# A change to a kernel

A Trainium2 kernel in raw Bass. Each change is traced through the code before it is run; then its result is given, and at the end why.

## The inputs

From the reference program:

~~~python
kernel_name = 'mk_cond_seq_d4_seqx_r4_b946c6'
~~~

The reference program's inputs, by name, type and shape:

~~~text
x: float32 [4, 512, 256]
cond_1024: float32 [4, 256]
L0_cond_norm1_w: float32 [256]
L0_cond_film1_w: float32 [256, 512]
L0_cond_film1_b: float32 [512]
L0_cond_q_w: float32 [256, 256]
L0_cond_q_b: float32 [256]
L0_cond_k_w: float32 [256, 256]
L0_cond_k_b: float32 [256]
L0_cond_v_w: float32 [256, 256]
L0_cond_v_b: float32 [256]
L0_cond_proj_w: float32 [256, 256]
L0_cond_proj_b: float32 [256]
L0_cond_norm2_w: float32 [256]
L0_cond_film2_w: float32 [256, 512]
L0_cond_film2_b: float32 [512]
L0_cond_mlp_w1: float32 [256, 1024]
L0_cond_mlp_b1: float32 [1024]
L0_cond_mlp_w2: float32 [1024, 256]
L0_cond_mlp_b2: float32 [256]
L1_cond_mat_qkv_w: float32 [768, 256]
L1_cond_q_bias: float32 [256]
L1_cond_v_bias: float32 [256]
L1_cond_scale_mul: float32 [1, 16, 1, 1]
L1_cond_proj_w: float32 [256, 256]
L1_cond_proj_b: float32 [256]
L1_cond_ada_w: float32 [1536, 256]
L1_cond_ada_b: float32 [1536]
L1_cond_fc1_w: float32 [1024, 256]
L1_cond_fc1_b: float32 [1024]
L1_cond_fc2_w: float32 [256, 1024]
L1_cond_fc2_b: float32 [256]
L2_cond_Wqkv: float32 [256, 768]
L2_cond_bqkv: float32 [768]
L2_cond_Wproj: float32 [256, 256]
L2_cond_bproj: float32 [256]
L2_cond_W1: float32 [256, 1024]
L2_cond_b1: float32 [1024]
L2_cond_W2: float32 [1024, 256]
L2_cond_b2: float32 [256]
L2_cond_Wt: float32 [256, 1536]
L2_cond_bt: float32 [1536]
L2_cond_g1: float32 [256]
L2_cond_be1: float32 [256]
L2_cond_g2: float32 [256]
L2_cond_be2: float32 [256]
L3_cond_ln_g: float32 [256]
L3_cond_ln_b: float32 [256]
L3_cond_Wg: float32 [256, 256]
L3_cond_bg: float32 [256]
L3_cond_Wb: float32 [256, 256]
L3_cond_bb: float32 [256]
L3_cond_Wqkv: float32 [768, 256]
L3_cond_bqkv: float32 [768]
L3_cond_Wp: float32 [256, 256]
L3_cond_bp: float32 [256]
L3_cond_W1: float32 [1024, 256]
L3_cond_b1: float32 [1024]
L3_cond_W2: float32 [256, 1024]
L3_cond_b2: float32 [256]
~~~

## The kernel

This version passes the check below. Parts that the changes do not touch are left out, as marked.

~~~python
from contextlib import ExitStack
import concourse.bass as bass
from concourse import mybir
F32 = mybir.dt.float32
F32R = mybir.dt.float32r
ALU = mybir.AluOpType
ACT = mybir.ActivationFunctionType
AX_X = mybir.AxisListType.X
LAYERS, BATCH, TOK, DIM, HID = 4, 4, 512, 256, 1024
HEADS, HD = 16, 16
P = 128
CH = DIM // P
TT = TOK // P
MT = HID // P
UNITS = HEADS // 4
JOBS = LAYERS * BATCH
TICKS = UNITS * TT
LEAD = 6
RING = 4
SBANKS = 3
PROBS = 8
BLK = 64
KS = 3 * HD
EPS = (1e-6, 1e-6, 1e-5, 1e-5)
SCALE = (DIM ** -0.5, 1.0, HD ** -0.5, 1.0)
C_Q, C_K, C_V, C_B1, C_MB, C_G, C_BE, N_COL = 0, 2, 4, 6, 14, 22, 26, 30
R_PB, R_FB, R_LB, POST_ROWS = 0, DIM, 2 * DIM, 3 * DIM
GATE_ROWS = 2 * DIM
LAYER_ROWS = POST_ROWS + GATE_ROWS
R_QK, R_SM, HEAD_ROWS = 0, 2 * DIM, 2 * DIM + HEADS
def layer(j):
    return j // BATCH
def batch(j):
    return j % BATCH
def multi(j):
    return layer(j) > 0
def prep(j):
    at = {t: [] for t in range(TICKS)}
    if j >= JOBS:
        return at
    at[0] += [("hT1", j, c) for c in range(CH)]
    if layer(j) == 1:
        at[2] += [("qktok", j, 0), ("qktok", j, 1)]
        at[3] += [("qkss", j, 0), ("qktok", j, 2), ("qkss", j, 1)]
        at[4] += [("qktok", j, 3), ("qkss", j, 2)]
        at[5] += [("qkss", j, 3), ("qkroot", j, 0), ("v", j, 0)]
        at[6] += [("qkrs", j, 0), ("v", j, 1), ("qknorm", j, 0), ("qknorm", j, 1)]
        at[7] += [("qknorm", j, 2), ("qknorm", j, 3)] + [(x, j, i) for i in range(2) for x in "qk"]
        at[7] += [("stack", UNITS * j, 0)]
    else:
        at[2] += [("q", j, 0)]
        at[3] += [("k", j, 0)]
        at[4] += [("q", j, 1)]
        at[5] += [("k", j, 1)]
        at[6] += [("v", j, 0), ("stack", UNITS * j, 0)]
        at[7] += [("v", j, 1)]
    at[9] += [("stack", UNITS * j + 1, 0)]
    at[12] += [("stack", UNITS * j + 2, 0)]
    return at
def post(j):
    at = {t: [] for t in range(TICKS)}
    if multi(j):
        at[1] += [("oT1", j, c) for c in range(TT)]
        at[2] += [("oT2", j, c) for c in range(CH)]
        at[3] += [("proj", j, 0)]
        at[4] += [("proj", j, 1)]
        at[5] += [("stat2", j, 0)]
        at[6] += [("norm2", j, 0)]
    if layer(j) < LAYERS - 1:
        at[7] += [("hT2", j, c) for c in range(CH)]
        for m, t in enumerate((8, 8, 9, 9, 10, 10, 11, 11)):
            at[t] += [("fc1", j, m)]
        at[10] += [("gelu", j, 0)]
        at[12] += [("gelu", j, 1)]
        for t in range(TT):
            at[12 + t] += [("fc2", j, t)]
    else:
        for t in range(TT):
            at[7 + t] += [("final", j, t)]
    return at
def spread(main, rest):
    out, n = [], 0
    for i, step in enumerate(main):
        out.append(step)
        upto = len(rest) * (i + 1) // len(main)
        out += rest[n:upto]
        n = upto
    return out + rest[n:]
def single_window(w):
    j, n = w - 1, w + 1
    hT2, fc1, fc2 = [], [], []
    if j >= 0:
        hT2 = [("hT2", j, c) for c in range(CH)]
        fc1 = [("fc1", j, m) for m in range(MT)]
        fc2 = [("fc2", j, t) for t in range(TT)]
    steps = hT2[:1] + [("scores0", w, 0)] + hT2[1:] + [("scores0", w, 1)] + fc1[:1]
    steps += [("soft0", w, 0), ("scores0", w, 2)] + fc1[1:2] + [("soft0", w, 1), ("scores0", w, 3)] + fc1[2:3]
    steps += [("soft0", w, 2)] + [("hT1", n, c) for c in range(CH)] + fc1[3:4] + [("soft0", w, 3)]
    if j >= 0:
# ... lines 100 to 106 left out
    stats = [("stat2", w, 0)]
    norms = [("norm2", w, 0)]
    if n + 1 <= BATCH + 1:
        stats += [("stat1", n + 1, 0)]
# ... lines 111 to 116 left out
    load = [("load_qkv", 1, i) for i in range(3)]
# ... lines 118 to 130 left out
    before, after = post(w - 1), prep(w + 1)
    plan, last = [], layer(w) == LAYERS - 1
# ... lines 133 to 186 left out
def mod_rows(l):
    return 2 if l < LAYERS - 1 else 1
# ... lines 189 to 210 left out
PLAN = plan_steps()
RINGED = ("hT1", "v", "qktok", "q", "k", "max", "shift", "oT1", "oT2", "proj", "hT2", "fc1",
          "fc2", "gate", "modrow", "mod", "pT0", "av0")
NTH, USE, USES = {}, {}, []
# ... lines 215 to 227 left out
PIECES = [s for s in PLAN if s[0].startswith("split")]
CUTS = [s for s in PLAN if s[0] in ("hT1", "hT2", "oT2", "av0")]
def nth(kind, a, i=0):
    return NTH[(kind, a, i)]
def use(kind, a, i=0):
    return USE[(kind, a, i)] + 1
def cond_blocks_kernel(nc, x, cond, cols, rows, wqkv, wp, w1, w2, wmod, wgate, out):
    x_v = x.rearrange("b (t p) d -> p b t d", p=P)
    out_v = out.rearrange("b (t p) d -> p b t d", p=P)
    with ExitStack() as ctx:
        def sb(name, shape, dt=F32):
            return ctx.enter_context(nc.sbuf_tensor(name, shape, dt))
        def sem(name):
            return ctx.enter_context(nc.semaphore(name))
        X = sb("X", [P, BATCH * TT, DIM])
        ident = sb("ident", [P, P])
        colv = sb("colv", [P, LAYERS, N_COL])
# ... lines 245 to 265 left out
        gates = sb("gates", [P, 2, 2 * DIM])
        tok1 = sb("tok1", [P, TT, DIM])
        tok2 = sb("tok2", [P, TT, DIM])
# ... lines 269 to 273 left out
        qk = sb("qk", [P, 4, TOK])
        sq = sb("sq", [P, TOK])
        mrow = sq[0:BATCH, :]
        qh = sb("qh", [P, 2, TOK], F32R)
        ql = sb("ql", [P, 2, TOK], F32R)
        kh = sb("kh", [P, 2, TOK], F32R)
        kl = sb("kl", [P, 2, TOK], F32R)
        SQ = [sb(f"SQ{i}", [P, 2, TOK], F32R) for i in range(4)]
        SK = [sb(f"SK{i}", [P, 2, TOK], F32R) for i in range(4)]
        VW = HEADS * (HD + 1)
        V = [sb(f"V{i}", [P, TT, VW + 16]) for i in range(2)]
# ... lines 285 to 295 left out
        ss = sb("ss", [P, TT, 2 * HEADS])
        rs = sb("rs", [P, TT, 2 * HEADS])
        rcp = sb("rcp", [P, 2, HEADS])
        nm0 = sb("nm0", [P, TT])
        nb0 = sb("nb0", [P, TT])
        sum0 = sb("sum0", [P, TT])
        rc0 = sb("rc0", [P, TT])
        ST = [ctx.enter_context(nc.psum_tensor(f"ST{i}", [P, TOK], F32)) for i in range(SBANKS)]
        AVB = ctx.enter_context(nc.psum_tensor("AVB", [P, TOK], F32))
        ring = [ctx.enter_context(nc.psum_tensor(f"ring{i}", [P, TOK], F32)) for i in range(RING)]
        def bank(kind, a, i=0):
            return ring[USE[(kind, a, i)] % RING]
        kinds = sorted({s[0] for s in PLAN if not s[0].startswith("load") and s[0] != "stack"})
        done = {k: sem("done_" + k) for k in kinds}
        pe_ring = sem("pe_ring")
        pe_scores = sem("pe_scores")
        pe_av = sem("pe_av")
        pe_s0 = sem("pe_s0")
        unit_out = sem("unit_out")
        hi_ready = sem("hi_ready")
        sq_ready = sem("sq_ready")
        var1, var2 = sem("var1"), sem("var2")
        hi_in = {k: sem("hi_" + k) for k in ("hT1", "hT2", "oT2", "av0")}
        w_hi = sem("w_hi")
        rstd1, rstd2 = sem("rstd1"), sem("rstd2")
# ... lines 321 to 323 left out
        y1, y2 = sem("y1"), sem("y2")
        stacked = [sem(f"stacked{i}") for i in range(4)]
        shifted = [sem(f"shifted{i}") for i in range(2)]
        x_in = [sem(f"x_in{b}") for b in range(BATCH)]
        cond_in, cols_in, rows_in = sem("cond_in"), sem("cols_in"), sem("rows_in")
        raw_in, in_w2 = sem("raw_in"), sem("in_w2")
        in_mod = [sem(f"in_mod{i}") for i in range(2)]
        in_gate, in_rowp, in_rowg = sem("in_gate"), sem("in_rowp"), sem("in_rowg")
        out_sem = sem("out_sem")
        dve_seq, act_seq, pool_seq = sem("dve_seq"), sem("act_seq"), sem("pool_seq")
        const_ready = sem("const_ready")
        cond_ready = sem("cond_ready")
        e_ready = sem("e_ready")
        clip_ready = sem("clip_ready")
        first_in = [sem(f"first_in{n}") for n in range(sum(s[1] == 0 for s in PIECES))]
        def STACK_IN(u):
            return 16 * 12 * ((u - UNITS * BATCH) // 4 + 1)
        def SHIFT_IN(u):
            return 16 * 2 * ((u - UNITS * BATCH) // 2 + 1)
        def slot_free(eng, u):
            if u - 4 >= UNITS * BATCH:
                eng.wait_ge(pe_scores, nth("scores", u - 4, 4 * TT - 1))
        def unit_job(u):
            return u // UNITS
        def wcond(l):
            return condS if l in (1, 2) else condT
        parts_of = {"split_qkv": (wqkv_h, wqkv_l), "split_wp": (wp_h, wp_l), "split_w1": (w1_h, w1_l)}
        def piece(kind, a, i):
            if a == 0:
                return gT[:, PIECES.index((kind, a, i)), :].rearrange("p (c n) -> p c n", c=CH)
            return raw[:, :, :]
        def whole(act, kind, a, i):
            n = CUTS.index((kind, a, i))
            if n >= 2:
                act.wait_ge(done[CUTS[n - 2][0]], nth(*CUTS[n - 2]))
            return full[:, n % 2, :]
        block = ctx.enter_context(nc.Block())
        @block.sync
        def _(sp):
            sp.dma_start(condT[:, :, :], cond.rearrange("(c p) b -> p c b", p=P)).then_inc(cond_in, 16)
            sp.dma_start(colv[:, :, :], cols).then_inc(cols_in, 16)
            sp.dma_start(X[:, 0:TT, :], x_v[:, 0]).then_inc(x_in[0], 16)
            for kind, a, i in PLAN:
# ... lines 367 to 397 left out
                elif kind == "load_gate":
# ... lines 399 to 405 left out
                    sp.dma_start(rowg[:, :], rows[r:r + GATE_ROWS].partition_broadcast(P)).then_inc(in_rowg, 16)
                elif kind == "stack":
                    j, g = divmod(a, UNITS)
                    sp.wait_ge(done["k"], nth("k", j, 1))
                    sp.wait_ge(done["q"], nth("q", j, 1))
                    slot_free(sp, a)
                    sp.wait_ge(const_ready, 1)
                    for stack, parts in ((SQ[a % 4], (qh, ql, qh)), (SK[a % 4], (kh, kh, kl))):
                        for r, part in enumerate(parts):
                            for par in range(2):
                                src = part[2 * HD * g + HD * par:2 * HD * g + HD * par + HD, :, :]
                                dst = stack[BLK * par + HD * r:BLK * par + HD * r + HD, :, :]
                                sp.dma_start(dst.bitcast(F32), src.bitcast(F32)).then_inc(stacked[a % 4], 16)
                elif kind == "shift":
                    sp.wait_ge(done["shift"], nth("shift", a))
                    for par in range(2):
                        d = SQ[a % 4][BLK * par + KS:BLK * par + KS + 1, :, :]
                        dst = bass.AP(d.tensor, d.offset, [[2 * TOK, 1], [P, 8], [1, P]]).bitcast(F32)
                        r = 32 * (a % 2) + 8 * par
                        s = cT[r:r + 8, :]
                        src = bass.AP(s.tensor, s.offset, [[P, 8], [P, 1], [1, P]]).bitcast(F32)
                        sp.dma_start(dst, s.bitcast(F32)).then_inc(shifted[a % 2], 16)
                elif kind == "final":
                    sp.wait_ge(done["final"], nth("final", a, i))
                    sp.dma_start(out_v[:, batch(a), i], tok2[:, i, :]).then_inc(out_sem, 16)
            sp.wait_ge(out_sem, 16 * BATCH * TT)
        @block.tensor
        def _(pe):
            def claim(kind, a, i):
                n = USE[(kind, a, i)]
                if n >= RING:
                    k, b, m = USES[n - RING]
                    pe.wait_ge({"proj": y1, "fc2": y2}.get(k, hi_in.get(k, done[k])), nth(k, b, m))
                return ring[n % RING]
            def product(out, stationary, moving, first, last):
                (sh, sl), (mh, ml) = stationary, moving
                pe.matmul(out, sh, mh, start=first, stop=False)
                pe.matmul(out, sh, ml, start=False, stop=False)
                return pe.matmul(out, sl, mh, start=False, stop=last)
            pe.wait_ge(const_ready, 1)
            for kind, a, i in PLAN:
                o = claim(kind, a, i) if kind in RINGED else None
                mm = None
                if kind in ("q", "k", "qktok", "v"):
                    pe.wait_ge(done["hT1"], nth("hT1", a, CH - 1))
                    pe.wait_ge(done["split_qkv"], nth("split_qkv", layer(a), 2))
                if kind == "modrow":
# ... lines 453 to 455 left out
                    for c in range(CH):
                        mm = pe.matmul(o[0:BATCH, :], wcond(a)[:, c, :], src[:, c, :],
                                       start=(c == 0), stop=(c == CH - 1))
                elif kind == "mod":
# ... lines 460 to 485 left out
                elif kind in ("q", "k"):
                    off = DIM * (kind == "k") + i * P
                    if layer(a) == 1:
                        pe.wait_ge(done["qknorm"], nth("qknorm", a, TT - 1))
                        for t in range(TT):
                            mm = pe.transpose(o[:, t * P:(t + 1) * P], qk[:, t, off:off + P], ident[:, :])
# ... lines 492 to 495 left out
                elif kind == "max":
                    if i == 0:
                        pe.wait_ge(stacked[a % 4], STACK_IN(a))
                    n, c = i % 4, i // 4
                    r = BLK * (n % 2)
# ... lines 501 to 505 left out
                elif kind == "scores":
# ... lines 507 to 509 left out
                    if t >= SBANKS:
                        pe.wait_ge(done["scores"], t + 1 - SBANKS)
                    else:
                        pe.wait_ge(exp0, BATCH * TT)
                    r = BLK * (n % 2)
                    mm = pe.matmul(ST[t % SBANKS][:, :], SK[a % 4][r:r + KS + 1, n // 2, c * P:(c + 1) * P],
                                   SQ[a % 4][r:r + KS + 1, n // 2, :], start=True, stop=True)
                    mm.then_inc(pe_scores, 1)
                    continue
                elif kind == "av":
                    j, g = divmod(a, UNITS)
# ... lines 521 to 525 left out
                    for n in range(4):
                        pe.wait_ge(done["scores"], 4 * t + n + 1)
                        h = 4 * g + n
                        mm = pe.matmul(AVB[32 * n:32 * n + 32, :], V[j % 2][:, i, (HD + 1) * h:(HD + 1) * h + 32],
                                       probs[:, (4 * t + n) % PROBS, :],
                                       start=(i == 0), stop=(i == TT - 1))
                    mm.then_inc(pe_av, 1)
                    continue
                elif kind == "scores0":
                    t = nth("scores0", a, i) - 1
                    if i == 0:
                        pe.wait_ge(done["q"], nth("q", a, 1))
                        pe.wait_ge(done["k"], nth("k", a, 1))
                    if t >= SBANKS:
                        pe.wait_ge(exp0, t + 1 - SBANKS)
                    for c in range(CH):
                        mm = pe.matmul(ST[t % SBANKS][:, :], qk[:, c, i * P:(i + 1) * P], qk[:, 2 + c, :],
                                       start=(c == 0), stop=(c == CH - 1))
                    mm.then_inc(pe_s0, 1)
                    continue
                elif kind == "pT0":
                    pe.wait_ge(done["soft0"], nth("soft0", a, i))
                    for t in range(TT):
                        mm = pe.transpose(o[:, t * P:(t + 1) * P], probs[:, i, t * P:(t + 1) * P], ident[:, :])
                elif kind == "av0":
                    pe.wait_ge(done["pT0"], nth("pT0", a, TT - 1))
                    pe.wait_ge(done["v"], nth("v", a, 1))
                    for t in range(TT):
                        mm = pe.matmul(o[:, :], V[a % 2][:, t, i * P:(i + 1) * P], oU[:, t, :],
                                       start=(t == 0), stop=(t == TT - 1))
                elif kind == "oT1":
                    pe.wait_ge(unit_out, UNITS * (a + 1 - BATCH))
                    for g in range(UNITS):
                        mm = pe.transpose(o[:, g * P:(g + 1) * P], oU[:, g, i * P:(i + 1) * P], ident[:, :])
                elif kind == "oT2":
                    pe.wait_ge(done["oT1"], nth("oT1", a, TT - 1))
                    for t in range(TT):
                        mm = pe.transpose(o[:, t * P:(t + 1) * P], tok2[:, t, i * P:(i + 1) * P], ident[:, :])
                elif kind == "proj":
                    if multi(a):
                        pe.wait_ge(done["oT2"], nth("oT2", a, CH - 1))
                    else:
# ... lines 568 to 588 left out
                if mm is not None:
                    mm.then_inc(pe_ring, 1)
        @block.scalar
        def _(act):
# ... lines 593 to 595 left out
            for kind, a, i in PLAN:
                if kind.startswith("split"):
# ... lines 598 to 601 left out
                    if a > 0:
                        last = {"split_qkv": ("v", a * BATCH - 1, 1), "split_wp": ("proj", a * BATCH - 1, 1),
                                "split_w1": ("fc1", a * BATCH - 1, MT - 1)}[kind]
                        act.wait_ge(pe_ring, use(*last))
                    act.activation(hi[:, :, DIM * i:DIM * (i + 1)], piece(kind, a, i), ACT.Copy).then_inc(w_hi, 1)
                elif kind == "headscale":
                    act.wait_ge(clip_ready, 1)
# ... lines 609 to 631 left out
                elif kind == "v":
                    act.wait_ge(pe_ring, use(kind, a, i))
                    if i == 0 and a >= 2:
                        if multi(a - 2):
                            act.wait_ge(pe_av, nth("av", UNITS * (a - 1) - 1, TT - 1))
                        else:
                            act.wait_ge(pe_ring, use("av0", a - 2, 1))
                    src = bank(kind, a, i)
                    if multi(a):
                        if layer(a) == 1 and batch(a) < 2 and i == 0:
                            act.wait_ge(done["vones"], batch(a) + 1)
                        for t in range(2):
                            dst = V[a % 2][:, 2 * i + t, 0:VW].rearrange("p (h e) -> p h e", e=HD + 1)[:, :, 0:HD]
                            ins = act.activation(dst, src[:, t * DIM:(t + 1) * DIM].rearrange("p (h d) -> p h d", d=HD),
                                                 ACT.Copy)
                        ins.then_inc(done["v"], 1)
                    else:
                        act.activation(V[a % 2][:, 2 * i:2 * i + 2, 0:DIM],
                                       src[:, :].rearrange("p (t d) -> p t d", t=2), ACT.Copy).then_inc(done["v"], 1)
                elif kind == "qkss":
                    t = nth(kind, a, i) - 1
                    act.wait_ge(done["qktok"], t + 1)
                    if t >= 1:
                        act.wait_ge(done["qkss"], t)
                    act.activation(sq[:, :], qk[:, i, :], ACT.Square).then_inc(sq_ready, 1)
                elif kind == "qkroot":
                    act.wait_ge(ss_ready, nth(kind, a))
                    act.activation(rs[:, :, :], ss[:, :, :], ACT.Sqrt).then_inc(done[kind], 1)
                elif kind in ("q", "k"):
                    l = layer(a)
                    act.wait_ge(pe_ring, use(kind, a, i))
                    col = (C_Q if kind == "q" else C_K) + i
                    if l == 0:
                        if a > 0:
                            act.wait_ge(pe_s0, nth("scores0", a - 1, TT - 1))
                        act.activation(qk[:, 2 * (kind == "k") + i, :], bank(kind, a, i)[:, :], ACT.Identity,
                                       bias=colv[:, l, col:col + 1]).then_inc(done[kind], 1)
                    else:
                        if a > BATCH:
                            for g in range(UNITS):
                                act.wait_ge(stacked[g], STACK_IN(UNITS * (a - 1) + g))
                        hi = qh if kind == "q" else kh
                        if l == 1:
                            act.activation(hi[:, i, :], bank(kind, a, i)[:, :], ACT.Copy).then_inc(hi_ready, 1)
                        else:
                            act.activation(hi[:, i, :], bank(kind, a, i)[:, :], ACT.Identity,
                                           bias=colv[:, l, col:col + 1]).then_inc(hi_ready, 1)
                elif kind == "scores":
                    n = nth("scores", a, i) - 1
                    act.wait_ge(pe_scores, n + 1)
                    if n >= PROBS:
                        act.wait_ge(pe_av, (n - PROBS) // 4 + 1)
                    elif n == 0:
                        act.wait_ge(pe_ring, use("pT0", BATCH - 1, TT - 1))
                    act.activation(probs[:, n % PROBS, :], ST[n % SBANKS][:, :], ACT.Exp,
                                   scale=SCALE[layer(unit_job(a))]).then_inc(done["scores"], 1)
                elif kind == "scores0":
                    t = nth("scores0", a, i) - 1
                    act.wait_ge(nb_ready, t + 1)
                    if t >= TT:
                        act.wait_ge(pe_ring, use("pT0", a - 1, i))
                        act.wait_ge(done["soft0"], nth("soft0", a - 1, i))
                    act.activation(probs[:, i, :], ST[t % SBANKS][:, :], ACT.Exp, bias=nb0[:, i:i + 1],
                                   scale=SCALE[0], accum_out=sum0[:, i:i + 1]).then_inc(exp0, 1)
                elif kind == "pT0":
# ... lines 697 to 699 left out
                    act.activation(oU[:, :, i * P:(i + 1) * P],
                                   bank(kind, a, i)[:, :].rearrange("p (k q) -> p k q", k=TT),
                                   ACT.Copy).then_inc(done[kind], 1)
                elif kind == "av0":
                    act.wait_ge(pe_ring, use(kind, a, i))
# ... lines 705 to 710 left out
                elif kind == "av" and i == TT - 1:
# ... lines 712 to 715 left out
                    if g == 0 and j == BATCH:
                        act.wait_ge(pe_ring, use("av0", j - 1, 1))
                    act.activation(oU[:, g, :], AVB[:, :], ACT.Copy).then_inc(unit_out, 1)
                elif kind == "oT2":
                    l = layer(a)
# ... lines 721 to 735 left out
        def _(dve):
            n_seq = [0]
            def link(ins):
                n_seq[0] += 1
                ins.then_inc(dve_seq, 1)
                dve.wait_ge(dve_seq, n_seq[0])
# ... lines 742 to 746 left out
            link(nc.vector.reciprocal(condE[:, :, :], condR[:, :, :]))
            nc.vector.tensor_tensor(condS[:, :, :], condT[:, :, :], condE[:, :, :], ALU.mult).then_inc(cond_ready, 1)
            dve.wait_ge(cols_in, 16)
            for kind, a, i in PLAN:
# ... lines 751 to 756 left out
                elif kind == "mod":
# ... lines 758 to 772 left out
                    link(nc.vector.tensor_tensor(sc, sc, be, ALU.mult))
                    nc.vector.tensor_tensor(modb[:, q, n:n + 2, :], sc, sh, ALU.add).then_inc(done["mod"], 1)
                elif kind == "fc1":
                    dve.wait_ge(pe_ring, use(kind, a, i))
# ... lines 777 to 782 left out
                    nc.vector.tensor_scalar(gT[:, i, :], bank(kind, a, i)[:, :], colv[:, layer(a), col:col + 1],
                                            None, ALU.add).then_inc(done[kind], 1)
                elif kind in ("hT1", "hT2", "oT2", "av0"):
                    dve.wait_ge(hi_in[kind], nth(kind, a, i))
# ... lines 787 to 792 left out
                elif kind == "gate":
# ... lines 794 to 798 left out
                    elif a - 2 >= BATCH:
                        dve.wait_ge(done["final"], nth("final", a - 2, TT - 1))
                    nc.vector.tensor_tensor(gates[:, a % 2, :], bank(kind, a)[:, :],
                                            rowg[:, :], ALU.add
                                            ).then_inc(done["gate"], 1)
                elif kind in ("stat1", "stat2"):
# ... lines 805 to 817 left out
                    if l == 0:
                        link(ins)
                        link(nc.vector.tensor_tensor(var[:, w, :], mv[:, w, :, 0], mv[:, w, :, 0], ALU.mult))
                        ins = nc.vector.tensor_tensor(var[:, w, :], var[:, w, :], mv[:, w, :, 1], ALU.add)
                    ins.then_inc(done[kind], 1)
                elif kind in ("norm1", "norm2"):
                    w = int(kind == "norm2")
                    l, b = layer(a), batch(a)
                    dst = tok2 if w else tok1
                    dve.wait_ge(rstd2 if w else rstd1, nth(kind, a))
                    if w:
                        if multi(a):
                            dve.wait_ge(pe_ring, use("oT2", a, CH - 1))
                        if a > 0 and not multi(a):
                            dve.wait_ge(pe_ring, use("hT2", a - 1, CH - 1))
                    elif a > 0:
                        dve.wait_ge(pe_ring, use("hT1", a - 1, CH - 1))
                    for t in range(TT):
                        if l == 0:
                            ins = nc.vector.tensor_scalar(dst[:, t, :], X[:, TT * b + t, :], rstd[:, w, t:t + 1],
                                                          None, ALU.mult)
                        else:
                            ins = nc.vector.tensor_scalar(dst[:, t, :], X[:, TT * b + t, :], mv[:, w, t, 0:1],
                                                          rstd[:, w, t:t + 1], ALU.subtract, ALU.mult)
                    ins.then_inc(done[kind], 1)
                elif kind == "qktok":
                    dve.wait_ge(pe_ring, use(kind, a, i))
                    if a == BATCH:
                        dve.wait_ge(pe_s0, nth("scores0", BATCH - 1, TT - 1))
                    else:
                        dve.wait_ge(pe_ring, use("k", a - 1, 1))
                    nc.vector.tensor_tensor(qk[:, i, :], bank(kind, a, i)[:, :], rowh[:, R_QK:R_QK + TOK],
                                            ALU.add).then_inc(done[kind], 1)
                elif kind == "qkss":
                    t = nth(kind, a, i) - 1
                    dve.wait_ge(sq_ready, t + 1)
                    if a > BATCH and i == 0:
                        dve.wait_ge(done["qkroot"], nth("qkroot", a - 1))
                    nc.vector.tensor_reduce(ss[:, i, :], sq[:, :].rearrange("p (h d) -> p h d", d=HD),
                                            AX_X, ALU.add).then_inc(done[kind], 1)
                elif kind == "qkroot":
                    dve.wait_ge(done["qkss"], nth("qkss", a, TT - 1))
                    nc.vector.tensor_scalar(ss[:, :, :], ss[:, :, :], 1e-24, None, ALU.max).then_inc(ss_ready, 1)
                elif kind == "qkrs":
                    dve.wait_ge(done["qkroot"], nth("qkroot", a))
                    link(nc.vector.reciprocal(rs[:, :, :], rs[:, :, :]))
                    dve.wait_ge(done["headscale"], 1)
                    nc.vector.tensor_tensor(rs[:, :, 0:HEADS], rs[:, :, 0:HEADS],
                                            smrow[:, :].unsqueeze(1).to_broadcast([P, TT, HEADS]), ALU.mult
                                            ).then_inc(done[kind], 1)
                elif kind == "qknorm":
                    dve.wait_ge(done["qkrs"], nth("qkrs", a))
                    r = rs[:, i, :].unsqueeze(2).to_broadcast([P, 2 * HEADS, HD])
                    v = qk[:, i, :].rearrange("p (h d) -> p h d", d=HD)
                    nc.vector.tensor_tensor(v, v, r, ALU.mult).then_inc(done[kind], 1)
                elif kind in ("q", "k"):
                    if not multi(a):
                        continue
                    l = layer(a)
                    col = (C_Q if kind == "q" else C_K) + i
                    hi, lo = (qh, ql) if kind == "q" else (kh, kl)
                    dve.wait_ge(hi_ready, (nth(kind, a, i) - nth(kind, BATCH, 0)) * 2 + 1 + (kind == "k"))
                    if l == 1:
                        nc.vector.tensor_tensor(lo[:, i, :], bank(kind, a, i)[:, :], hi[:, i, :].bitcast(F32),
                                                ALU.subtract).then_inc(done[kind], 1)
                    else:
                        nc.vector.scalar_tensor_tensor(out=lo[:, i, :], in0=bank(kind, a, i)[:, :],
                                                       scalar=colv[:, l, col:col + 1], in1=hi[:, i, :].bitcast(F32),
                                                       op0=ALU.add, op1=ALU.subtract).then_inc(done[kind], 1)
                elif kind == "max":
                    n, c = i % 4, i // 4
                    col = ((n % 2) * 2 + n // 2) * TT + c
                    dve.wait_ge(pe_ring, use(kind, a, i))
                    if i == 0 and a - 2 >= UNITS * BATCH:
                        dve.wait_ge(pe_ring, use("shift", a - 2))
                    nc.vector.tensor_reduce(m16[:, a % 2, col:col + 1], bank(kind, a, i)[:, :], AX_X, ALU.max,
                                            negate=True).then_inc(done["max"], 1)
                elif kind == "shift":
                    dve.wait_ge(pe_ring, use(kind, a))
                    if a - 2 >= UNITS * BATCH:
                        dve.wait_ge(shifted[a % 2], SHIFT_IN(a - 2))
                    nc.vector.tensor_copy(cT[32 * (a % 2):32 * (a % 2) + 16, :], bank(kind, a)[0:16, 0:P]).then_inc(done["shift"], 1)
                elif kind == "scores0":
                    t = nth(kind, a, i) - 1
                    dve.wait_ge(pe_s0, t + 1)
                    if t >= TT:
                        dve.wait_ge(exp0, t + 1 - TT)
                    link(nc.vector.tensor_reduce(nm0[:, i:i + 1], ST[t % SBANKS][:, :], AX_X, ALU.max, negate=True))
                    nc.vector.tensor_scalar(nb0[:, i:i + 1], nm0[:, i:i + 1], SCALE[0], None, ALU.mult
                                            ).then_inc(nb_ready, 1)
                elif kind == "soft0":
                    dve.wait_ge(exp0, nth(kind, a, i))
                    link(nc.vector.reciprocal(rc0[:, i:i + 1], sum0[:, i:i + 1]))
                    nc.vector.tensor_scalar(probs[:, i, :], probs[:, i, :], rc0[:, i:i + 1], None,
                                            ALU.mult).then_inc(done["soft0"], 1)
                elif kind == "oT1":
                    dve.wait_ge(pe_ring, use(kind, a, i))
                    if i == 0 and layer(a - 1) < LAYERS - 1:
                        dve.wait_ge(pe_ring, use("hT2", a - 1, CH - 1))
                    elif i == 0:
                        dve.wait_ge(out_sem, 16 * nth("final", a - 1, TT - 1))
                    b = bank(kind, a, i)[:, :].rearrange("p (h e) -> p h e", e=32)
                    link(nc.vector.reciprocal(rcp[:, i % 2, :], b[:, :, HD]))
# ... lines 921 to 923 left out
                elif kind in ("proj", "fc2"):
# ... lines 925 to 935 left out
                    else:
                        nc.vector.tensor_tensor(tmp[:, i, :], bank(kind, a, i)[:, 0:DIM], rowp[:, off:off + DIM],
                                                ALU.add).then_inc(y2, 1)
        @block.gpsimd
        def _(pool):
            n_seq = [0]
            def link(ins):
                n_seq[0] += 1
                ins.then_inc(pool_seq, 1)
                pool.wait_ge(pool_seq, n_seq[0])
            link(nc.gpsimd.memset(ident[:, :], 0.0))
            pool.wait_ge(dve_seq, 1)
            nc.gpsimd.affine_select(out=ident[:, :], in_=ident[:, :], compare_op=ALU.not_equal, fill=1.0, base=0,
                                    pattern=[[-1, P]], channel_multiplier=1).then_inc(const_ready, 1)
            for kind, a, i in PLAN:
                if kind.startswith("split"):
                    hi, lo = [w[:, :, DIM * i:DIM * (i + 1)] for w in parts_of[kind]]
                    pool.wait_ge(w_hi, PIECES.index((kind, a, i)) + 1)
                    nc.gpsimd.tensor_tensor(lo, piece(kind, a, i), hi.bitcast(F32), ALU.subtract
                                            ).then_inc(done[kind], 1)
                elif kind in ("stat1", "stat2"):
                    w, l = int(kind == "stat2"), layer(a)
                    pool.wait_ge(done[kind], nth(kind, a))
                    src = var[:, w, :] if l == 0 else mv[:, w, :, 1]
                    if a > 0:
                        pool.wait_ge(done["norm2" if w else "norm1"], nth("norm2" if w else "norm1", a - 1))
                    link(nc.gpsimd.tensor_scalar(rstd[:, w, :], src, EPS[l], None, ALU.add))
                    nc.gpsimd.tensor_tensor(rstd[:, w, :], rstd[:, w, :], mhalf[:, 0:TT], ALU.pow
                                            ).then_inc(rstd2 if w else rstd1, 1)
                elif kind in ("proj", "fc2"):
                    l, b = layer(a), batch(a)
                    n, t = (2, 2 * i) if kind == "proj" else (1, i)
                    pool.wait_ge(y1 if kind == "proj" else y2, nth(kind, a, i))
                    y = tmp[:, t:t + n, :]
                    if l in (1, 2):
                        pool.wait_ge(done["gate"], nth("gate", a))
                        off = 0 if kind == "proj" else DIM
                        g = gates[:, a % 2, off:off + DIM].unsqueeze(1).to_broadcast([P, n, DIM])
                        link(nc.gpsimd.tensor_tensor(y, y, g, ALU.mult))
                    xs = X[:, TT * b + t:TT * b + t + n, :]
                    if kind == "proj":
                        pool.wait_ge(done["norm1"], nth("norm1", a))
                    else:
                        pool.wait_ge(done["norm2"], nth("norm2", a))
                    nc.gpsimd.tensor_tensor(xs, xs, y, ALU.add).then_inc(done[kind], 1)
                    if l == LAYERS - 1 and i == 0:
                        pool.wait_ge(done["gate"], nth("gate", a))
                        gm, bt = gates[:, a % 2, 0:DIM], gates[:, a % 2, DIM:2 * DIM]
                        link(nc.gpsimd.tensor_tensor(sq[:, 0:DIM], gm, rowp[:, R_LB:R_LB + DIM], ALU.mult))
                        nc.gpsimd.tensor_tensor(gm, gm, rowp[:, R_FB:R_FB + DIM], ALU.mult)
                        link(nc.gpsimd.tensor_tensor(bt, bt, sq[:, 0:DIM], ALU.add))
                elif kind == "final":
                    l, b = layer(a), batch(a)
                    pool.wait_ge(done["norm2"], nth("norm2", a))
                    t = tok2[:, i, :]
                    link(nc.gpsimd.tensor_tensor(t, t, gates[:, a % 2, 0:DIM], ALU.mult))
                    link(nc.gpsimd.tensor_tensor(t, t, gates[:, a % 2, DIM:2 * DIM], ALU.add))
                    nc.gpsimd.tensor_tensor(t, t, X[:, TT * b + i, :], ALU.add).then_inc(done["final"], 1)
LOG100 = 4.605170185988092
def kernel(**inputs):
    import numpy as np
    import concourse.bacc as bacc
    from concourse.bass_utils import run_bass_kernel_spmd
    g = {k: np.asarray(v) for k, v in inputs.items()}
    one, zero = np.ones(DIM, np.float32), np.zeros(DIM, np.float32)
    def regroup(w):
        return w.reshape(HEADS, HD, 3, -1).transpose(2, 0, 1, 3).reshape(3 * DIM, -1)
    def parts(w, order):
        return np.concatenate([w[..., DIM * n:DIM * (n + 1)] for n in order], axis=-1)
    def by_unit(w, blocks):
        out = [w[..., DIM * n:DIM * (n + 1)] for n in range(w.shape[-1] // DIM)]
        for n in range(blocks):
            v = out[n].reshape(-1, UNITS, 2, 2, HD).transpose(0, 2, 1, 3, 4)
            out[n] = v.reshape(w.shape[:-1] + (DIM,))
        return np.concatenate(out, axis=-1)
    wqkv = np.stack([
        np.concatenate([g["L0_cond_q_w"], g["L0_cond_k_w"], g["L0_cond_v_w"]], axis=1),
        by_unit(g["L1_cond_mat_qkv_w"].T, 2), by_unit(g["L2_cond_Wqkv"], 2), by_unit(regroup(g["L3_cond_Wqkv"]).T, 2)])
    wp = np.stack([g["L0_cond_proj_w"], g["L1_cond_proj_w"].T, g["L2_cond_Wproj"], g["L3_cond_Wp"].T])
    w1 = np.stack([g["L0_cond_mlp_w1"], g["L1_cond_fc1_w"].T, g["L2_cond_W1"]])
    w2 = np.stack([g["L0_cond_mlp_w2"], g["L1_cond_fc2_w"].T, g["L2_cond_W2"]])
    ada1, adab1 = g["L1_cond_ada_w"].T, g["L1_cond_ada_b"]
    ada2, adab2 = g["L2_cond_Wt"], g["L2_cond_bt"]
# ... lines 1019 to 1047 left out
    for name, a in host.items():
        a = np.ascontiguousarray(a)
        arrays[f"in_{name}"] = a
        args.append(nc.dram_tensor(f"in_{name}", a.shape, mybir.dt.from_np(a.dtype), kind="ExternalInput").ap())
    out = nc.dram_tensor("out", (BATCH, TOK, DIM), F32, kind="ExternalOutput").ap()
# ... lines 1053 to 1056 left out
~~~

## The check

Each version is built for the chip and then run in the instruction-level simulator with its race detector on. The run must end, and the outputs must be finite and agree with the reference within bounds. A version can fail by a data race, a semaphore race, a deadlock, NaN or inf, wrong values, a read of memory that it has not written, or a refusal by the build. The simulator fills memory that was never written with NaN and refuses most reads of bytes that still belong to an earlier tile. The race detector takes semaphore waits and drains, with what follows from them, as order. Queue order serves between TensorE's matmuls and transposes, except in the row-tile case below; on another engine it does not order a compute instruction's write after an earlier compute instruction's read, whatever the distance. It also counts as data races, when nothing orders them, two engines on one PSUM bank and 32-partition quadrant, reads included; two matmuls from different row tiles of one tiling mode into one bank and quadrant; and two Pool instructions in which different Q7 cores both read or both write the same 16 partitions, the cores being counted from each operand's start partition. A wait on an engine's compute instruction covers its earlier compute instructions. Most reads of SBUF or PSUM bytes last written under another tensor's name are refused, padding included.

## Change 1, to the kernel above

~~~diff
--- before.py
+++ after.py
@@ -45,8 +45,8 @@
         at[4] += [("qktok", j, 3), ("qkss", j, 2)]
         at[5] += [("qkss", j, 3), ("qkroot", j, 0), ("v", j, 0)]
         at[6] += [("qkrs", j, 0), ("v", j, 1), ("qknorm", j, 0), ("qknorm", j, 1)]
-        at[7] += [("qknorm", j, 2), ("qknorm", j, 3)] + [(x, j, i) for i in range(2) for x in "qk"]
-        at[7] += [("stack", UNITS * j, 0)]
+        at[7] += [("qknorm", j, 2), ("qknorm", j, 3), ("q", j, 0), ("k", j, 0)]
+        at[8] += [("q", j, 1), ("k", j, 1), ("stack", UNITS * j, 0)]
     else:
         at[2] += [("q", j, 0)]
         at[3] += [("k", j, 0)]
@@ -77,6 +77,7 @@
     else:
         for t in range(TT):
             at[7 + t] += [("final", j, t)]
+            at[10 + t] += [("store", j, t)]
     return at
 def spread(main, rest):
     out, n = [], 0
@@ -305,7 +306,7 @@
         ring = [ctx.enter_context(nc.psum_tensor(f"ring{i}", [P, TOK], F32)) for i in range(RING)]
         def bank(kind, a, i=0):
             return ring[USE[(kind, a, i)] % RING]
-        kinds = sorted({s[0] for s in PLAN if not s[0].startswith("load") and s[0] != "stack"})
+        kinds = sorted({s[0] for s in PLAN if not s[0].startswith("load") and s[0] not in ("stack", "store")})
         done = {k: sem("done_" + k) for k in kinds}
         pe_ring = sem("pe_ring")
         pe_scores = sem("pe_scores")
@@ -335,6 +336,8 @@
         cond_ready = sem("cond_ready")
         e_ready = sem("e_ready")
         clip_ready = sem("clip_ready")
+        gates_ready = sem("gates_ready")
+        final_dve = sem("final_dve")
         first_in = [sem(f"first_in{n}") for n in range(sum(s[1] == 0 for s in PIECES))]
         def STACK_IN(u):
             return 16 * 12 * ((u - UNITS * BATCH) // 4 + 1)
@@ -425,8 +428,13 @@
                         s = cT[r:r + 8, :]
                         src = bass.AP(s.tensor, s.offset, [[P, 8], [P, 1], [1, P]]).bitcast(F32)
                         sp.dma_start(dst, s.bitcast(F32)).then_inc(shifted[a % 2], 16)
-                elif kind == "final":
-                    sp.wait_ge(done["final"], nth("final", a, i))
+                elif kind == "store":
+                    if a < JOBS - 1:
+                        sp.wait_ge(done["final"], nth("final", a, i))
+                    elif i % 2:
+                        sp.wait_ge(final_dve, i // 2 + 1)
+                    else:
+                        sp.wait_ge(done["final"], nth("final", a, 0) + i // 2)
                     sp.dma_start(out_v[:, batch(a), i], tok2[:, i, :]).then_inc(out_sem, 16)
             sp.wait_ge(out_sem, 16 * BATCH * TT)
         @block.tensor
@@ -539,8 +547,8 @@
                     if t >= SBANKS:
                         pe.wait_ge(exp0, t + 1 - SBANKS)
                     for c in range(CH):
-                        mm = pe.matmul(ST[t % SBANKS][:, :], qk[:, c, i * P:(i + 1) * P], qk[:, 2 + c, :],
-                                       start=(c == 0), stop=(c == CH - 1))
+                        mm = product(ST[t % SBANKS][:, :], [x[:, c, i * P:(i + 1) * P] for x in (qh, ql)],
+                                     [x[:, c, :] for x in (kh, kl)], c == 0, c == CH - 1)
                     mm.then_inc(pe_s0, 1)
                     continue
                 elif kind == "pT0":
@@ -661,21 +669,17 @@
                     l = layer(a)
                     act.wait_ge(pe_ring, use(kind, a, i))
                     col = (C_Q if kind == "q" else C_K) + i
-                    if l == 0:
-                        if a > 0:
-                            act.wait_ge(pe_s0, nth("scores0", a - 1, TT - 1))
-                        act.activation(qk[:, 2 * (kind == "k") + i, :], bank(kind, a, i)[:, :], ACT.Identity,
-                                       bias=colv[:, l, col:col + 1]).then_inc(done[kind], 1)
+                    if a > BATCH:
+                        for g in range(UNITS):
+                            act.wait_ge(stacked[g], STACK_IN(UNITS * (a - 1) + g))
+                    elif a > 0:
+                        act.wait_ge(pe_s0, nth("scores0", a - 1, TT - 1))
+                    hi = qh if kind == "q" else kh
+                    if l == 1:
+                        act.activation(hi[:, i, :], bank(kind, a, i)[:, :], ACT.Copy).then_inc(hi_ready, 1)
                     else:
-                        if a > BATCH:
-                            for g in range(UNITS):
-                                act.wait_ge(stacked[g], STACK_IN(UNITS * (a - 1) + g))
-                        hi = qh if kind == "q" else kh
-                        if l == 1:
-                            act.activation(hi[:, i, :], bank(kind, a, i)[:, :], ACT.Copy).then_inc(hi_ready, 1)
-                        else:
-                            act.activation(hi[:, i, :], bank(kind, a, i)[:, :], ACT.Identity,
-                                           bias=colv[:, l, col:col + 1]).then_inc(hi_ready, 1)
+                        act.activation(hi[:, i, :], bank(kind, a, i)[:, :], ACT.Identity,
+                                       bias=colv[:, l, col:col + 1]).then_inc(hi_ready, 1)
                 elif kind == "scores":
                     n = nth("scores", a, i) - 1
                     act.wait_ge(pe_scores, n + 1)
@@ -840,11 +844,17 @@
                             ins = nc.vector.tensor_scalar(dst[:, t, :], X[:, TT * b + t, :], mv[:, w, t, 0:1],
                                                           rstd[:, w, t:t + 1], ALU.subtract, ALU.mult)
                     ins.then_inc(done[kind], 1)
+                elif kind == "final" and a == JOBS - 1 and i % 2:
+                    b, t = batch(a), tok2[:, i, :]
+                    if i == 1:
+                        dve.wait_ge(done["norm2"], nth("norm2", a))
+                        dve.wait_ge(gates_ready, 4)
+                    link(nc.vector.tensor_tensor(t, t, gates[:, a % 2, 0:DIM], ALU.mult))
+                    link(nc.vector.tensor_tensor(t, t, gates[:, a % 2, DIM:2 * DIM], ALU.add))
+                    nc.vector.tensor_tensor(t, t, X[:, TT * b + i, :], ALU.add).then_inc(final_dve, 1)
                 elif kind == "qktok":
                     dve.wait_ge(pe_ring, use(kind, a, i))
-                    if a == BATCH:
-                        dve.wait_ge(pe_s0, nth("scores0", BATCH - 1, TT - 1))
-                    else:
+                    if a > BATCH:
                         dve.wait_ge(pe_ring, use("k", a - 1, 1))
                     nc.vector.tensor_tensor(qk[:, i, :], bank(kind, a, i)[:, :], rowh[:, R_QK:R_QK + TOK],
                                             ALU.add).then_inc(done[kind], 1)
@@ -871,12 +881,10 @@
                     v = qk[:, i, :].rearrange("p (h d) -> p h d", d=HD)
                     nc.vector.tensor_tensor(v, v, r, ALU.mult).then_inc(done[kind], 1)
                 elif kind in ("q", "k"):
-                    if not multi(a):
-                        continue
                     l = layer(a)
                     col = (C_Q if kind == "q" else C_K) + i
                     hi, lo = (qh, ql) if kind == "q" else (kh, kl)
-                    dve.wait_ge(hi_ready, (nth(kind, a, i) - nth(kind, BATCH, 0)) * 2 + 1 + (kind == "k"))
+                    dve.wait_ge(hi_ready, (nth(kind, a, i) - 1) * 2 + 1 + (kind == "k"))
                     if l == 1:
                         nc.vector.tensor_tensor(lo[:, i, :], bank(kind, a, i)[:, :], hi[:, i, :].bitcast(F32),
                                                 ALU.subtract).then_inc(done[kind], 1)
@@ -983,11 +991,14 @@
                         gm, bt = gates[:, a % 2, 0:DIM], gates[:, a % 2, DIM:2 * DIM]
                         link(nc.gpsimd.tensor_tensor(sq[:, 0:DIM], gm, rowp[:, R_LB:R_LB + DIM], ALU.mult))
                         nc.gpsimd.tensor_tensor(gm, gm, rowp[:, R_FB:R_FB + DIM], ALU.mult)
-                        link(nc.gpsimd.tensor_tensor(bt, bt, sq[:, 0:DIM], ALU.add))
+                        nc.gpsimd.tensor_tensor(bt, bt, sq[:, 0:DIM], ALU.add).then_inc(gates_ready, 1)
                 elif kind == "final":
+                    if a == JOBS - 1 and i % 2:
+                        continue
                     l, b = layer(a), batch(a)
                     pool.wait_ge(done["norm2"], nth("norm2", a))
                     t = tok2[:, i, :]
+                    pool.wait_ge(gates_ready, b + 1)
                     link(nc.gpsimd.tensor_tensor(t, t, gates[:, a % 2, 0:DIM], ALU.mult))
                     link(nc.gpsimd.tensor_tensor(t, t, gates[:, a % 2, DIM:2 * DIM], ALU.add))
                     nc.gpsimd.tensor_tensor(t, t, X[:, TT * b + i, :], ALU.add).then_inc(done["final"], 1)
~~~

### Trace

1. The diff in order.
- `prep`, layer 1: `q1`, `k1` and the unit 0 stack move from tick 7 to tick 8.
- `post`, last layer: adds `store` at ticks 10 to 13; `kinds` excludes it.
- New semaphores: `gates_ready`, `final_dve`.
- SP: output DMAs move from `final` to `store`, with split waits for job 15.
- PE `scores0`: reads `qh/ql/kh/kl` through `product` instead of `qk`.
- ACT `q/k`: layer 0 writes `qh/kh` and increments `hi_ready`, with a `pe_s0` wait for a = 1..4.
- DVE: takes `final` i = 1, 3 of job 15; `qktok` drops its `pe_s0` wait at a = 4; `q/k` now runs for layer 0 with a rebased `hi_ready` count.
- Pool: the last `link` on `bt` becomes a `gates_ready` increment; `final` waits `gates_ready`; job 15 skips odd i.

2. Does `hi_ready` match its new count? Every `q` or `k` step on ACT adds one, in all layers. `nth` is 1-based, as `nth("scores0", a, i) - 1` shows. DVE waits `(nth - 1) * 2 + 1 + (kind == "k")`. Job 0 in the order q0, k0, q1, k1 gives 1, 2, 3, 4. Job 4 has `nth` = 9 and 10, giving 17, 18, 19, 20, after 16 increments from layer 0. Job 15 ends at (32 - 1) * 2 + 2 = 64, which is 16 * 4. The printed layer 1 lists keep q0, k0 then q1, k1, and the other branch has them at ticks 2, 3, 4, 5. The layer 0 order lies in the left-out lines of `single_window` and `plan_steps`; nothing printed contradicts the count.

3. Who writes what layer 0 `scores0` reads? ACT writes `hi[:, i, :]` for i = 0, 1, and DVE writes `lo[:, i, :]`, each under its own name. PE waits `done["q"]` and `done["k"]` at `nth(.., a, 1)`, and both are now incremented only by DVE, after the lo write. That write follows `hi_ready`, so the hi write is covered as well. All 128 partitions, both chunks and 512 columns are written before the first read.

4. Shapes and accumulation: `x[:, c, i*P:(i+1)*P]` is [128, 128], `x[:, c, :]` is [128, 512], all F32R, and the output is one 2 KiB bank. With c = 0 the first of three matmuls has start, the next two do not; c = 1 has start nowhere and stop on its third. That is one accumulation group of six. The Trainium skill's PSUM page says that the first matmul clears the bank's written bits and later ones add, which gives the sum wanted. The dropped `ql*kl` term is second order, so values stay close. The comprehension variable `x` does not leak.

5. Can ACT overwrite `qh` while an earlier job reads it? For a = 1, 2, 3 and also a = 4, `elif a > 0` waits `pe_s0` at `nth("scores0", a - 1, 3)`, which is 4, 8, 12, 16. PE reads of `qh/ql/kh/kl` by job a - 1 are then complete. DVE's read of the old hi came before `done["q"]`, on which PE waited. DVE's rewrite of lo follows `hi_ready`, hence `pe_s0`. For a > 4 the stack DMA counts on `stacked[g]` serve as before.

6. Ring bank reads: ACT reads the bank, then DVE reads it after `hi_ready`, never together. PE's `claim` waits `done[k]`, now from DVE, the later reader. The bank and quadrant rule holds.

7. Is there a new cycle through DVE in layer 0? DVE at `q`, a waits ACT, and ACT waits PE's `scores0` (a - 1, 3). The last needs `exp0` of (a - 1, 0), which needs `nb_ready` from DVE. In the printed `single_window`, all four `scores0` of w and their earlier work precede `hT1` of n, on which `q` of n depends. DVE has passed them, so the chain points backward.

8. Removed wait in `qktok`: it protected `qk` from PE's layer 0 reads. Those reads and the ACT writes into `qk` are gone, so at a = 4 no printed earlier access exists. For a = 5 the wait on `use("k", 4, 1)` covers PE's transposes.

9. Does tick 8 put the stack after its first `max`? Unit 1 is stacked at 9 and unit 2 at 12 in the same plan. Where `max` stands is in `multi_window`, left out. `LEAD = 6` with 16 ticks suggests tick 10 for unit 0, after 8. SP's waits on `done["k"]`, `done["q"]` remain after the `q1`, `k1` steps, because all three are in one list in that order.

10. Gates on Pool. The old `link` after `bt` is gone. Per last-layer job b the increment makes 1, 2, 3, 4. Pool `final` waits `b + 1` before reading gates. The next job's first write to `sq[:, 0:DIM]` comes after that wait, so the write after the `bt` read of `sq` is ordered. The unlinked `gm` write is earlier on Pool than the incremented instruction, and a wait covers earlier ones. Does DVE's `gate` for a overwrite early? It waits `done["final"]` of a - 2, which lies behind the same `gates_ready`.

11. Job 15's split. DVE at i = 1 waits `norm2` for 15 and `gates_ready` 4, so both halves of `gates[:, 1, :]` are final. It works on `tok2[:, 1]` and `tok2[:, 3]`, Pool on 0 and 2: disjoint. Each three-step chain is linked on `dve_seq`; i = 3 needs no new wait, since i = 1 waited. X was already read by `norm2` on DVE, which depends on the projection adds, and layer 3 has no `fc2` to write X again. Operands are SBUF, fp32, [128, 256], legal on DVE.

12. Store counts. `nth("final", 15, 0)` = 13. Pool adds 13 at i = 0 and 14 at i = 2; SP waits 13 + 0 and 13 + 1. `final_dve` is 1 at i = 1 and 2 at i = 3; SP waits 1 and 2. No other printed wait asks for 15 or 16 of `done["final"]`; `gate` asks at most for job 13. Sixteen DMAs give 256, as the closing wait expects.

13. Reuse of `tok2`: DVE `oT1` of a = 13 waits `out_sem` 64, all four DMAs of job 12, full count. The stores stand at ticks 10 to 13, ahead of the next window's tick 1. How the tail of `plan_steps` emits ticks above 10 is left out; `final` i = 3 at 10 is listed before `store` i = 0 of the same tick. Two more semaphores should fit in the 256 on the core that the Trainium skill's overview gives, of which some are reserved.

14. Weighing: no printed line shows a fault. The riskiest new access is the layer 0 rewrite of `qh/kh` under PE's reads, closed by `act.wait_ge(pe_s0, nth("scores0", a - 1, TT - 1))`. What remains is the unseen layer 0 order of `q` and `k` and the placing of ticks in the left-out plan code. The forecast is a pass.

Verdict before the run: it passes the check (chance of passing: 84 in 100).

### Result

The version passed the check.

## Why change 1 passed

A near version deadlocked:

~~~text
DeadlockException: Deadlock detected!
simulate(): machine quiescent with 5 timeline(s) still parked — deadlock:
  Core 0: SP is stuck at I-1079 (DMACopy, kernel.py:434): done_final (Sem104) is 14 and must be >= 15. Everything found on this core that adds to it has run; PL I-18377 (TensorTensor, kernel.py:1000) is the last in program order.
  Core 0: PL is stuck at I-18392 (EventSemaphore, just after kernel.py:1000): barrier_Pool_Activation_PE_DVE_SP_gather (Sem96) is 3 and must be >= 4. SP I-18389 (Drain, just after kernel.py:434) would add 1, but comes 3 instructions after I-1079, where SP is stuck.
[cut]
~~~

From that version to this one:

~~~diff
--- before.py
+++ after.py
@@ -430,6 +430,10 @@
                         sp.dma_start(dst, s.bitcast(F32)).then_inc(shifted[a % 2], 16)
                 elif kind == "store":
-                    last = a == JOBS - 1 and i % 2
-                    sp.wait_ge(final_dve if last else done["final"], i // 2 + 1 if last else nth("final", a, i))
+                    if a < JOBS - 1:
+                        sp.wait_ge(done["final"], nth("final", a, i))
+                    elif i % 2:
+                        sp.wait_ge(final_dve, i // 2 + 1)
+                    else:
+                        sp.wait_ge(done["final"], nth("final", a, 0) + i // 2)
                     sp.dma_start(out_v[:, batch(a), i], tok2[:, i, :]).then_inc(out_sem, 16)
             sp.wait_ge(out_sem, 16 * BATCH * TT)
~~~

The place most easily broken is the count SP waits on for the last job's output. In job 15, Pool meets `if a == JOBS - 1 and i % 2:` and skips i = 1 and 3, which DVE finishes on `final_dve`. `done["final"]` therefore gains 12 from jobs 12 to 14 and two from job 15, ending at 14.

`nth("final", a, i)` still counts every planned step: 13, 14, 15, 16. The near version used it for even i, so i = 2 waited for 15. Its message says so: `done_final` "is 14 and must be >= 15", and everything that adds to it "has run". Pool then waits at the closing barrier for SP.

This version waits `nth("final", a, 0) + i // 2`, which is 13 and 14, and `final_dve` at 1 and 2 for odd i. Each value equals the increment of the instruction that wrote that `tok2` slice.

The deciding rule comes from the code and the message: a wait must ask for no more than its semaphore's increments supply.

The layer 0 rewrite of `qh`/`kh` is kept behind PE's reads by `act.wait_ge(pe_s0, nth("scores0", a - 1, TT - 1))`, and `gates_ready` replaces the removed `link` on Pool.

On a chip. No chip run of this version is shown, and a pass in the simulator leaves that open.

The trace in hindsight. The forecast was right. Step 12 decided it: 13 and 14 on `done["final"]`, 1 and 2 on `final_dve`. The near version's message confirms that `done_final` ends at 14; the counts on `final_dve` rest on the code.

Step 13 is false in "`final` i = 3 at 10 is listed before `store` i = 0 of the same tick". The loop appends `store` 0 to `at[10]` at t = 0 and `final` 3 at t = 3, so the store comes first. It is harmless, since store 0 needs only `final` 0, at tick 7.

Step 9's "suggests tick 10" is a guess over left-out lines. Steps 2 and 13 also leave open the layer 0 order of `q` and `k` and the tail of the plan; the simulator pass settles those for the checker only.

To carry over. When some steps of a counted kind move to another engine and semaphore, recount what the old semaphore still receives, and compare every wait that takes its value from the plan index, as `nth` does here.
